# A change to a kernel

A Trainium2 kernel in raw Bass. Each change is traced through the code before it is run; then its result is given, and at the end why.

## The inputs

From the reference program:

~~~python
kernel_name = 'mk_conv_seq_d2_conv_nchw512_39b11b'
~~~

The reference program's inputs, by name, type and shape:

~~~text
x: float32 [8, 512, 32, 32]
L0_conv_norm_w: float32 [512]
L0_conv_norm_b: float32 [512]
L0_conv_qkv_w: float32 [1536, 512]
L0_conv_qkv_b: float32 [1536]
L0_conv_proj_w: float32 [512, 512]
L0_conv_proj_b: float32 [512]
L1_conv_gn_gamma: float32 [512]
L1_conv_gn_beta: float32 [512]
L1_conv_q_w: float32 [512, 512]
L1_conv_q_b: float32 [512]
L1_conv_k_w: float32 [512, 512]
L1_conv_k_b: float32 [512]
L1_conv_v_w: float32 [512, 512]
L1_conv_v_b: float32 [512]
L1_conv_proj_w: float32 [512, 512]
L1_conv_proj_b: float32 [512]
~~~

## The kernel

This version passes the check below. Parts that the changes do not touch are left out, as marked.

~~~python
from contextlib import ExitStack
import numpy as np
import concourse.bass as bass
from concourse import mybir
F32 = mybir.dt.float32
F16 = mybir.dt.float16
ALU = mybir.AluOpType
ACT = mybir.ActivationFunctionType
AX = mybir.AxisListType
ABSMAX = bass.bass_isa.ReduceOp.max
P = 128
B, C, T = 8, 512, 1024
CT = C // P
TT = T // P
HALF = 512
HEADS = 8
CH = C // HEADS
PAIRS = HEADS // 2
GROUP = C // 32
EPS0, EPS1 = 1e-5, 1e-6
WSC = 512.0
ZSC = 64.0
QSC = 1.0 / (WSC * ZSC * 2)
PSC = 4096.0
UNITS_PAIR = 2 * TT
UNITS0 = PAIRS * UNITS_PAIR
UNITS = UNITS0 + TT
QUARTERS = TT // 2
PV_PAIR = QUARTERS
PV0 = PAIRS * PV_PAIR
PVS = PV0 + 2 * QUARTERS
FILL = 6
G_PROJ0 = (PAIRS - 1) * FILL
G_PROJ1 = G_PROJ0 + CT
G_G = G_PROJ1 + CT
G_U = G_G + 2 * CT
G_NEXT = G_U + TT
GROUPS = G_NEXT + FILL
SPLITS = GROUPS - 2 * CT
STACK_INC = 4 * 16
V_INC = W_INC = 2 * 16
LAG0 = 3
PV_LAG = UNITS_PAIR // QUARTERS + LAG0
STEPS0 = UNITS_PAIR + PV_LAG + 1
AHEAD = 7
SLOTS = 4
def spread_chunks(first_step, per_step):
    steps, n = {}, 0
    for st, k in enumerate(per_step, first_step):
        steps[st] = [divmod(n + i, 4) for i in range(k)]
        n += k
    return steps
FILL_CHUNKS = spread_chunks(AHEAD, (2,) * 8 + (2, 2, 1, 1, 1, 1))
PROJ_CHUNKS = spread_chunks(17, (2, 2, 2, 2, 2, 3, 3))
NEXT_CHUNKS = spread_chunks(4, (4,) * FILL)
NEXT_AHEAD = {9: (0, 1), 10: (2,), 11: (3, 4, 5, 6)}
STEPS1 = TT + 4
def finished(chunks, st):
    return [j for j, i in chunks.get(st, ()) if i == 3]
def group_count(b, m):
    return b * GROUPS + (FILL + m + 1)
def split_count(b, m):
    return b * SPLITS + (FILL + (m if m < G_PROJ0 else m - 2 * CT) + 1)
def unit_count(b, n):
    return b * UNITS + (n + 1)
def staged_pv(b, v):
    return b * PVS + (v + 2)
def used_pv(b, v):
    return b * PVS + (v + 3)
def pair_unit(u):
    return (u % 4) // 2, 2 * (u // 4) + u % 2
def build(nc, x, w, y, consts, scratch, scratch_b):
    ctx = ExitStack()
    with ctx:
        def sb(name, cols, dt=F32):
            return ctx.enter_context(nc.sbuf_tensor(name, [P, cols], dt))
        def sem(name):
            return ctx.enter_context(nc.semaphore(name))
        def f16(ap):
            return ap.bitcast(F16)
        xin = sb("xin", CT * T)
        r2 = sb("x1_att", 2 * CT * T)
        r1 = sb("probs_t", 8192)
# ... lines 84 to 92 left out
        wm1 = sb("wm1", 2 * CT * C, F16)
        wu1 = sb("wu1", 2 * CT * C, F16)
# ... lines 95 to 97 left out
        small = sb("small", 160)
        xin_v = xin[:, :].rearrange("p (c t) -> p c t", c=CT)
# ... lines 100 to 119 left out
        wp0_v = wp0[:, :].rearrange("p (s c o) -> p s c o", s=2, c=CT)
        wm1_v = wm1[:, :].rearrange("p (s c o) -> p s c o", s=2, c=CT)
        wu1_v = wu1[:, :].rearrange("p (s c o) -> p s c o", s=2, c=CT)
        ident = cst[:, 0:P]
        gavg = cst[:, P:2 * P]
        w0t = r2[:, 0:6144].rearrange("p (c o) -> p c o", c=CT)
        wp0t = r2[:, 6144:8192].rearrange("p (c o) -> p c o", c=CT)
        wq1, wk1, wv1 = (r3[:, 2048 * i:2048 * i + 2048].rearrange("p (j c) -> p j c", j=CT) for i in range(3))
        m_raw = z0buf[:, 0:2048].rearrange("p (c o) -> p c o", c=CT)
        u_raw = z0buf[:, 2048:4096].rearrange("p (c o) -> p c o", c=CT)
        wp1t = globuf[:, :].rearrange("p (c o) -> p c o", c=CT)
        gain_row = stgbuf[:, 0:C]
        w0s = [f16(r1[:, 3072 * s:3072 * s + 3072]).rearrange("p (c n j o) -> p c n j o", c=CT, n=3, j=PAIRS)
               for s in range(2)]
        gain0, shift0 = vec[:, 0:4], vec[:, 4:8]
        bqkv, bp0_in = vec[:, 8:20], vec[:, 20:24]
        gain1, shift1 = vec[:, 24:28], vec[:, 28:32]
        bq1, bv1, bp1_in = vec[:, 32:36], vec[:, 36:40], vec[:, 40:44]
        b_qkv = small[:, 0:12]
        b_g = small[:, 12:16]
        b_out1 = small[:, 16:20]
        b_out0 = small[:, 20:24]
        tops = small[:, 24:28]
        inv = small[:, 28:32]
        exp_scale = small[:, 32:34]
        out_scale = small[:, 34:36]
        b_qk = small[:, 36:44].rearrange("p (n j) -> p n j", n=2)
        tmp = small[:, 52:76]
# ... lines 148 to 157 left out
        scores = ctx.enter_context(nc.psum_tensor("scores", [P, 2, 2, HALF], F32))
        trans = ctx.enter_context(nc.psum_tensor("transposed", [P, 2, T], F16))
        pv = ctx.enter_context(nc.psum_tensor("pv", [P, HALF], F32))
        proj = ctx.enter_context(nc.psum_tensor("proj", [P, HALF], F32))
        loaded0, loaded1, loadedv = sem("loaded0"), sem("loaded1"), sem("loadedv")
        bank_filled, bank_read = sem("bank_filled"), sem("bank_read")
        bias_sums, bias0_ready, bias_proj = sem("bias_sums"), sem("bias0_ready"), sem("bias_proj")
        tops_in, tops_out = sem("tops_in"), sem("tops_out")
        setup_chain = sem("setup_chain")
        w0_split, w0_stored = sem("w0_split"), sem("w0_stored")
        pvs_full, pvs_used = sem("pvs_full"), sem("pvs_used")
        with nc.Block() as block:
            @block.sync
            def _(sp):
                for dst, name in ((wq1, "q1"), (wk1, "k1"), (wv1, "v1"), (wp1t, "p1_t")):
                    sp.dma_start(dst, w[name].rearrange("(j p) c -> p j c", p=P)).then_inc(loaded1, 16)
                sp.dma_start(vec[:, 0:44], w["vectors"]).then_inc(loadedv, 16)
                sp.dma_start(cst[:, :], consts).then_inc(loadedv, 16)
                sp.dma_start(gain_row, w["gain1"].rearrange("(a n) -> a n", a=1).broadcast_to([P, C])).then_inc(loadedv, 16)
                for dst, name in ((w0t, "qkv_t"), (wp0t, "p0_t")):
                    sp.dma_start(dst, w[name].rearrange("(j p) c -> p j c", p=P)).then_inc(loaded0, 16)
                sp.wait_ge(w0_split, 1)
                for s in range(2):
                    for p in range(PAIRS + 1):
                        sp.dma_start(scratch[p, :, s * 1536:s * 1536 + 1536].rearrange("p (c n o) -> p c n o", c=CT, n=3),
                                     w0s[s][:, :, :, p % PAIRS, :]).then_inc(w0_stored, 16)
                for p in range(PAIRS + 1):
                    sp.dma_start(scratch_b[p], b_qk[:, :, p % PAIRS], allow_slow_non_contiguous=True).then_inc(w0_stored, 16)
                sp.wait_ge(w0_stored, 3 * (PAIRS + 1) * 16)
            @block.gpsimd
            def _(pool):
                nc.gpsimd.memset(neg_half, -0.5).then_inc(pvs_used, 2)
                pool.wait_ge(tops_in, 1)
                nc.gpsimd.partition_all_reduce(tops, tmp[:, 0:4], P, ABSMAX).then_inc(tops_out, 1)
            @block.tensor
            def _(pe):
                banks = [scores[:, k // 2, k % 2, :] for k in range(4)]
                fill = 0
                pe.wait_ge(loaded1, 4 * 16)
                for a_nat, b_v in ((wq1, wk1), (wv1, wp1t)):
                    for c in range(CT):
                        if fill >= 4:
                            pe.wait_ge(bank_read, fill - 3)
                        for k in range(CT):
                            last = nc.tensor.matmul(banks[fill % 4], a_nat[:, k, c * P:c * P + P], b_v[:, k, :],
                                                    start=(k == 0), stop=(k == CT - 1))
                        last.then_inc(bank_filled, 1)
                        fill += 1
                pe.wait_ge(loadedv, 3 * 16)
                pe.wait_ge(loaded0, 2 * 16)
                pe.wait_ge(bank_read, 2 * CT)
                for o in range(12):
                    for c in range(CT):
                        nc.tensor.matmul(proj[:, o:o + 1], w0t[:, c, o * P:o * P + P], shift0[:, c:c + 1],
                                         start=(c == 0), stop=(c == CT - 1))
                for o in range(CT):
                    cols = slice(o * P, o * P + P)
                    for k, (a, v) in enumerate([(m_raw, shift1), (wk1, bq1)]):
                        for c in range(CT):
                            nc.tensor.matmul(proj[:, 12 + o:13 + o], a[:, c, cols], v[:, c:c + 1],
                                             start=(k + c == 0), stop=(k == 1 and c == CT - 1))
                for o in range(CT):
                    cols = slice(o * P, o * P + P)
                    for k, (a, v) in enumerate([(u_raw, shift1), (wp1t, bv1)]):
                        for c in range(CT):
                            last = nc.tensor.matmul(proj[:, 16 + o:17 + o], a[:, c, cols], v[:, c:c + 1],
                                                    start=(k + c == 0), stop=(k == 1 and c == CT - 1))
                last.then_inc(bias_sums, 1)
                pe.wait_ge(bias0_ready, 1)
                for o in range(CT):
                    for c in range(CT):
                        last = nc.tensor.matmul(pv[:, o:o + 1], wp0t[:, c, o * P:o * P + P], b_qkv[:, 8 + c:9 + c],
                                                start=(c == 0), stop=(c == CT - 1))
                last.then_inc(bias_proj, 1)
            @block.scalar
            def _(act):
                banks = [scores[:, k // 2, k % 2, :] for k in range(4)]
                for n, d in enumerate([raw[:, c, :] for raw in (m_raw, u_raw) for c in range(CT)]):
                    act.wait_ge(bank_filled, n + 1)
                    nc.scalar.activation(d, banks[n % 4], ACT.Copy).then_inc(bank_read, 1)
                act.wait_ge(loadedv, 3 * 16)
                nc.scalar.activation(ident16[:, :], ident, ACT.Copy).then_inc(pvs_full, 1)
            @block.vector
            def _(dve):
                chain = 0
                def step(ins):
                    nonlocal chain
                    chain += 1
                    ins.then_inc(setup_chain, 1)
                    dve.wait_ge(setup_chain, chain)
                v = nc.vector
                dve.wait_ge(loadedv, 3 * 16)
                dve.wait_ge(bias_sums, 1)
                v.tensor_tensor(b_qkv, proj[:, 0:12], bqkv, ALU.add).then_inc(bias0_ready, 1)
                dve.wait_ge(bias0_ready, 1)
                step(v.tensor_tensor(b_g, proj[:, 12:16], gain1, ALU.mult))
                step(v.tensor_tensor(b_out1, proj[:, 16:20], bp1_in, ALU.add))
                for c in range(CT):
                    step(v.tensor_scalar(m_raw[:, c, :], m_raw[:, c, :], gain1[:, c:c + 1], None, ALU.mult))
                    step(v.tensor_tensor(m_raw[:, c, :], m_raw[:, c, :], gain_row, ALU.mult))
                    step(v.tensor_scalar(u_raw[:, c, :], u_raw[:, c, :], gain1[:, c:c + 1], None, ALU.mult))
                for c in range(CT):
                    step(v.tensor_reduce(tmp[:, 8 + c:9 + c], w0t[:, c, :], AX.X, ALU.max, apply_absolute_value=True))
                step(v.tensor_tensor(tmp[:, 8:12], tmp[:, 8:12], gain0, ALU.mult))
                step(v.tensor_reduce(tmp[:, 0:1], tmp[:, 8:12], AX.X, ALU.max, apply_absolute_value=True))
                step(v.tensor_reduce(tmp[:, 4:5], b_qkv, AX.X, ALU.max, apply_absolute_value=True))
                step(v.tensor_reduce(tmp[:, 1:2], wp0t, AX.XY, ALU.max, apply_absolute_value=True))
                step(v.tensor_reduce(tmp[:, 2:3], m_raw, AX.XY, ALU.max, apply_absolute_value=True))
                step(v.tensor_reduce(tmp[:, 5:6], b_g, AX.X, ALU.max, apply_absolute_value=True))
                step(v.tensor_reduce(tmp[:, 3:4], u_raw, AX.XY, ALU.max, apply_absolute_value=True))
                step(v.tensor_tensor(tmp[:, 0:1], tmp[:, 0:1], tmp[:, 4:5], ALU.max))
                v.tensor_tensor(tmp[:, 2:3], tmp[:, 2:3], tmp[:, 5:6], ALU.max).then_inc(tops_in, 1)
                dve.wait_ge(tops_out, 1)
                step(v.tensor_scalar(tops, tops, 1e-30, None, ALU.max))
                step(v.reciprocal(inv, tops))
                step(v.tensor_scalar(tmp[:, 0:4], inv, 0.5, None, ALU.mult))
                step(v.tensor_scalar(small[:, 36:44], b_qkv[:, 0:8], tmp[:, 0:1], None, ALU.mult))
                step(v.tensor_scalar(b_g, b_g, tmp[:, 2:3], None, ALU.mult))
                dve.wait_ge(bias_proj, 1)
                step(v.tensor_tensor(b_out0, pv[:, 0:4], bp0_in, ALU.add))
                step(v.tensor_tensor(tmp[:, 4:5], tops[:, 0:1], tops[:, 0:1], ALU.mult))
                step(v.tensor_scalar(exp_scale[:, 0:1], tmp[:, 4:5], 4.0 / CH ** 0.5, None, ALU.mult))
                step(v.tensor_scalar(exp_scale[:, 1:2], tops[:, 2:3], 2.0 / (ZSC * C ** 0.5), None, ALU.mult))
                step(v.tensor_tensor(tmp[:, 5:6], tops[:, 0:1], tops[:, 1:2], ALU.mult))
                step(v.tensor_scalar(out_scale[:, 0:1], tmp[:, 5:6], 2.0 / WSC, None, ALU.mult))
                step(v.tensor_scalar(out_scale[:, 1:2], tops[:, 3:4], 2.0 / PSC, None, ALU.mult))
                step(v.tensor_scalar(inv, inv, WSC, None, ALU.mult))
                step(v.tensor_scalar(tmp[:, 0:4], gain0, inv[:, 0:1], None, ALU.mult))
                for c in range(CT):
                    step(v.tensor_scalar(w0t[:, c, :], w0t[:, c, :], tmp[:, c:c + 1], None, ALU.mult))
                step(v.tensor_copy(w0s[0].rearrange("p c n j o -> p (c n j o)"), w0t.rearrange("p c o -> p (c o)")))
                v.tensor_tensor(w0s[1].rearrange("p c n j o -> p (c n j o)"), w0t.rearrange("p c o -> p (c o)"),
                                w0s[0].rearrange("p c n j o -> p (c n j o)"), ALU.subtract).then_inc(w0_split, 1)
                for k, (raw, pair) in enumerate(((wp0t, wp0_v), (m_raw, wm1_v), (u_raw, wu1_v))):
                    step(v.tensor_scalar(raw, raw, inv[:, k + 1:k + 2], None, ALU.mult))
                    step(v.tensor_copy(pair[:, 0], raw))
                    step(v.tensor_tensor(pair[:, 1], raw, pair[:, 0], ALU.subtract))
        x_loaded, y_stored = sem("x_loaded"), sem("y_stored")
        w_loaded = sem("w_loaded")
        stack_a, stack_b, v_moved = sem("stack_a"), sem("stack_b"), sem("v_moved")
        scores_done, neg_max_done, bias_done = sem("scores_done"), sem("neg_max_done"), sem("bias_done")
# ... lines 299 to 308 left out
        GN_CHAIN = 10
        def per_batch(eng, body):
            with eng.Fori(0, B - 1) as b:
                body(b, False)
            body(B - 1, True)
        def per_pair(eng, b, body):
            with eng.Fori(0, PAIRS - 1) as p:
                body(p, False)
            body(PAIRS - 1, True)
        def probs_t_of(u, s):
            head, tile = pair_unit(u)
            return probs_t[:, (u // 4) % 2, head, s, :, (tile % 2) * P:(tile % 2) * P + P]
        def free_within(v0):
            def free(u):
                return v0 + u // 4 - 1 if u % 4 == 0 and u >= 8 else None
            return free
        def free_across(v0):
            return lambda u: v0 - 1 if u == 0 else None
        def free_next_batch(v0):
            return lambda u: v0 if u == 2 else v0 - 2 if u == 0 else None
        def free1(v0, u):
            return v0 + 2 * (u // 2 - 1) if u % 2 == 0 and u >= 4 else None
        def free_nothing(u):
            return None
        def back(u):
            return SLOTS
        def back_first(u):
            return SLOTS if u >= SLOTS else None
        def back_next_batch(u):
            return 2 if u < 2 else SLOTS
        with nc.Block() as block:
            @block.sync
            def _(sp):
                def stacks_of(head, done):
                    rows = slice(head * CH, head * CH + CH)
                    low, high = slice(0, CH), slice(CH, P)
                    for dst, src in ((stacks[low, 1:3, head], qk_nat[rows, 1, :, :]),
                                     (stacks[high, 1:3, head], qk_nat[rows, 1, :, :]),
                                     (stacks[low, 0, head], qk_nat[rows, 0, 0, :]),
                                     (stacks[high, 0, head], qk_nat[rows, 0, 1, :])):
                        sp.dma_start(dst, src).then_inc(done, 16)
                def move_v(*halves):
                    for s in halves:
                        sp.dma_start(v_cur[:, s], v_nat[:, s]).then_inc(v_moved, 16)
                def load_x(b):
                    sp.dma_start(xin_v, x[b].rearrange("(c p) t -> p c t", p=P)).then_inc(x_loaded, 16)
                def load_w(p):
                    sp.dma_start(f16(wcurbuf[:, 0:1536]), scratch[p]).then_inc(w_loaded, 16)
                    sp.dma_start(b_cur, scratch_b[p]).then_inc(w_loaded, 16)
                load_x(0)
                load_w(0)
                sp.wait_ge(stg_used, 4)
                stacks_of(0, stack_a)
# ... lines 362 to 365 left out
                def batch(b, last):
                    def pair(p, last_pair):
                        bp = b * UNITS + p * UNITS_PAIR
                        if not last_pair:
# ... lines 370 to 383 left out
                    for q in range(QUARTERS):
# ... lines 385 to 391 left out
                        sp.dma_start(y[b].rearrange("(c p) t -> p c t", p=P)[:, :, cols], x1[:, :, cols])\
                          .then_inc(y_stored, 16)
                    if not last:
                        sp.wait_ge(stg_used, group_count(b, G_NEXT + 5))
                        load_w(1)
                        move_v(0)
                    sp.wait_ge(y_stored, (b * QUARTERS + QUARTERS) * 16)
                    if not last:
                        move_v(1)
                per_batch(sp, batch)
            @block.tensor
            def _(pe):
                THREE = ((0, 0), (0, 1), (1, 0))
                def products(out, terms, first, last):
                    for i, (lhs, rhs) in enumerate(terms):
                        for k, (a, c) in enumerate(THREE):
                            mm = nc.tensor.matmul(out, lhs(a), rhs(c), start=(first and i + k == 0),
                                                  stop=(last and i == len(terms) - 1 and k == 2))
                    return mm
                def group(out, terms):
                    return products(out, terms, True, True)
                def qkv_chunk(j, i):
                    if j < 4:
                        n, cols = (1, 0)[j // 2], slice((j % 2) * HALF, (j % 2) * HALF + HALF)
                        return products(proj[:, :], [(lambda s: w_cur[:, s, i, n, :], lambda s: z0[:, s, i, cols])],
                                        i == 0, i == 3)
                    rows = slice((4 * (j - 4) + i) * P, (4 * (j - 4) + i) * P + P)
                    return group(proj[:, i * P:i * P + P],
                                 [(lambda s, c=c: z0[:, s, c, rows], lambda s, c=c: w_cur[:, s, c, 2, :])
                                  for c in range(CT)])
                def qkv_chunks(chunks, count):
                    for j, i in chunks:
                        if i == 0:
                            pe.wait_ge(stg_full, count + j)
                        mm = qkv_chunk(j, i)
                        if i == 3:
                            mm.then_inc(group_done, 1)
                def transpose(n, slot, s, first=False):
                    ready, done, kept = ((hi_done, trans_hi, kept_hi), (lo_done, trans_lo, kept_lo))[s]
                    src = (probs_hi, probs_lo)[s]
                    if not first:
                        pe.wait_ge(kept, n - 1)
                    pe.wait_ge(ready, n)
                    for j in range(TT):
                        last = nc.tensor.transpose(trans[:, s, j * P:j * P + P], src[slot][:, j * P:j * P + P],
                                                   ident16[:, :])
                    last.then_inc(done, 1)
                def scores0(n0, st, moved, prologue=False):
                    head, tile = pair_unit(st)
# ... lines 441 to 451 left out
                def unit_step(n0, st, moved, prologue=False, between=lambda: None):
                    if st < UNITS_PAIR:
                        scores0(n0, st, moved, prologue)
                    u = st - LAG0
                    if 0 <= u < UNITS_PAIR:
                        transpose(n0 + (u + 1), u % SLOTS, 0, first=prologue and u == 0)
                    between()
                    if 0 <= u < UNITS_PAIR:
                        transpose(n0 + (u + 1), u % SLOTS, 1, first=prologue and u == 0)
                def gn_sums(n):
                    for k in range(2):
                        pe.wait_ge(gn_in, 2 * n + (k + 1))
                        nc.tensor.matmul(proj[:, k * CT:k * CT + CT], gavg,
                                         gn[:, 0, :] if k == 0 else gn[:, 3, :],
                                         start=True, stop=True).then_inc(gn_out, 1)
                gn_sums(0)
                pe.wait_ge(z_done0, CT)
# ... lines 469 to 479 left out
                def batch(b, last):
                    def pair(p, last_pair):
                        n0 = b * UNITS + p * UNITS_PAIR
                        v0 = b * PVS + p * PV_PAIR
                        m0 = b * GROUPS + p * FILL + FILL
                        moved = b * PAIRS + p + 1
                        def pv_chunk(st):
                            for q in range(QUARTERS):
                                j = st - (4 * q + PV_LAG)
                                if 0 <= j < 4:
# ... lines 490 to 503 left out
                                    if j == 3:
                                        mm.then_inc(pv_done, 1)
                        def fill(st):
                            pv_chunk(st)
                            if not last_pair:
# ... lines 509 to 527 left out
                    def out_proj_chunk(o, half, bank, i):
                        cols = slice(half * HALF, half * HALF + HALF)
                        return products(bank[:, :], [(lambda s: wp0_v[:, s, i, o * P:o * P + P],
                                                      lambda s: att[:, s, i, cols])], i == 0, i == 3)
# ... lines 532 to 606 left out
            @block.scalar
            def _(act):
                def exponentials(n, par, slot, layer, back):
                    act.wait_ge(bias_done, n)
                    if back is not None:
                        act.wait_ge(lo_done, n - back)
                    nc.scalar.activation(probs32[slot], scores[:, par, :, :].rearrange("p a t -> p (a t)"), ACT.Exp,
                                         bias=exp_bias[:, par:par + 1], scale=exp_scale[:, layer:layer + 1],
                                         accum_out=row_sum[:, par:par + 1]).then_inc(exp_done, 1)
                def rescale(n, par, slot):
                    act.wait_ge(inv_done, n)
                    nc.scalar.activation(probs32[slot], probs32[slot], ACT.Copy, scale=row_inv[:, par:par + 1])\
                      .then_inc(rescaled, 1)
                def keep_lo(n, dst, free):
                    act.wait_ge(trans_lo, n)
                    if free is not None:
                        act.wait_ge(pv_done, free)
                    nc.scalar.activation(dst, trans[:, 1, :].rearrange("p (j t) -> p j t", j=TT), ACT.Copy)\
                      .then_inc(kept_lo, 1)
                def unit_step(n0, st, free, back, between=lambda: None):
                    u = st - 1
                    if 0 <= u < UNITS_PAIR and u % 2 == 0:
                        rescale(n0 + (u + 1), 0, u % SLOTS)
                    if st < UNITS_PAIR:
                        exponentials(n0 + (st + 1), st % 2, st % SLOTS, 0, back(st))
                    between()
                    u = st - LAG0
                    if 0 <= u < UNITS_PAIR:
                        keep_lo(n0 + (u + 1), probs_t_of(u, 1), free(u))
                def stage(count, m, src, scale, bias, two_back=True):
                    act.wait_ge(group_done, count)
                    if two_back:
                        act.wait_ge(stg_used, count - 2)
                    if bias is None:
                        nc.scalar.activation(stg[:, m % 2, :], src, ACT.Copy, scale=scale).then_inc(stg_full, 1)
                    else:
                        nc.scalar.activation(stg[:, m % 2, :], src, ACT.Identity, scale=scale, bias=bias)\
                          .then_inc(stg_full, 1)
                def qkv_stage(count, j, two_back=True):
                    n = (1, 0)[j // 2] if j < 4 else None
                    bias = None if n is None else b_cur[:, n:n + 1]
                    stage(count, j, proj[:, :], QSC, bias, two_back)
                def normalise(src, count, first=False):
                    act.wait_ge(z_coef, count)
                    for half in range(2):
                        for c in range(CT):
                            if half == 1:
                                act.wait_ge(z_done0, (count - 1) * CT + (c + 1))
                            elif not first:
                                act.wait_ge(z_done1, (count - 2) * CT + (c + 1))
                            nc.scalar.activation(zst[:, c, :], src[:, c, half * HALF:half * HALF + HALF], ACT.Identity,
                                                 scale=gn[:, 8, c:c + 1], bias=gn[:, 9, c:c + 1]).then_inc(z32_done, 1)
                act.wait_ge(x_loaded, 16)
                normalise(xin_v, 1, first=True)
                for j in range(FILL):
# ... lines 662 to 664 left out
                def batch(b, last):
                    def pair(p, last_pair):
                        n0 = b * UNITS + p * UNITS_PAIR
                        v0 = b * PVS + p * PV_PAIR
                        m0 = b * GROUPS + p * FILL + FILL
                        def others(st):
                            for q in range(QUARTERS):
                                if st == 4 * q + PV_LAG + 3:
                                    act.wait_ge(pv_done, v0 + (q + 1))
                                    act.wait_ge(pvs_used, v0 + (q + 1))
                                    nc.scalar.activation(pvs[:, q % 2, 0:256], pv[:, 0:256], ACT.Copy, scale=1.0 / PSC)\
# ... lines 676 to 737 left out
                def row_max(n, par, layer):
                    dve.wait_ge(scores_done, n)
                    v.tensor_reduce(neg_max[:, par:par + 1], scores[:, par, :, :], AX.XY, ALU.max, negate=True)\
                     .then_inc(neg_max_done, 1)
                    dve.wait_ge(neg_max_done, n)
                    v.tensor_scalar(exp_bias[:, par:par + 1], neg_max[:, par:par + 1], exp_scale[:, layer:layer + 1],
                                    None, ALU.mult).then_inc(bias_done, 1)
                def row_inverse(n, par):
                    dve.wait_ge(exp_done, n)
                    v.tensor_scalar(row_scaled[:, par:par + 1], row_sum[:, par:par + 1], 1.0 / PSC, None, ALU.mult)\
                     .then_inc(sum_scaled, 1)
                    dve.wait_ge(sum_scaled, n)
                    v.reciprocal(row_inv[:, par:par + 1], row_scaled[:, par:par + 1]).then_inc(inv_done, 1)
                def split(n, h, par, slot, back):
                    if par == 1:
                        dve.wait_ge(inv_done, n)
                        v.tensor_scalar(probs32[slot], probs32[slot], row_inv[:, par:par + 1], None, ALU.mult)\
                         .then_inc(rescaled_odd, 1)
                        dve.wait_ge(rescaled_odd, h)
                    else:
                        dve.wait_ge(rescaled, h)
                    if back is not None:
                        dve.wait_ge(trans_hi, n - back)
                    v.tensor_copy(probs_hi[slot], probs32[slot]).then_inc(hi_done, 1)
                def keep_hi(n, dst, free):
                    dve.wait_ge(trans_hi, n)
                    if free is not None:
                        dve.wait_ge(pv_done, free)
                    v.tensor_copy(dst, trans[:, 0, :].rearrange("p (j t) -> p j t", j=TT)).then_inc(kept_hi, 1)
                def unit_step(n0, h0, st, free, back):
                    if 0 <= st - 1 < UNITS_PAIR:
                        row_inverse(n0 + st, (st - 1) % 2)
                    if st < UNITS_PAIR:
                        row_max(n0 + (st + 1), st % 2, 0)
                    if 0 <= st - 1 < UNITS_PAIR:
                        split(n0 + st, h0 + ((st - 1) // 2 + 1), (st - 1) % 2, (st - 1) % SLOTS, back(st - 1))
                    u = st - LAG0
                    if 0 <= u < UNITS_PAIR:
                        keep_hi(n0 + (u + 1), probs_t_of(u, 0), free(u))
                def group_hi(dst, m, count):
                    dve.wait_ge(stg_full, count)
                    v.tensor_copy(dst, stg[:, m % 2, :]).then_inc(stg_hi, 1)
                def qkv_hi(j, count):
                    if j < 4:
                        cols = slice((j % 2) * HALF, (j % 2) * HALF + HALF)
                        group_hi(qk_nat[:, (1, 0)[j // 2], 0, cols], j, count)
                    else:
                        group_hi(v_nat[:, 0, 4 * (j - 4):4 * (j - 4) + 4, :].rearrange("p j c -> p (j c)"), j, count)
                def stats(src, c, half):
                    v.bn_stats(gn_stats[:, c * 12 + half * 6:c * 12 + half * 6 + 6],
                               src[:, c, half * HALF:half * HALF + HALF]).then_inc(gn_chain, 1)
# ... lines 789 to 791 left out
                    def step(ins):
                        done[0] += 1
                        ins.then_inc(gn_chain, 1)
                        dve.wait_ge(gn_chain, base + done[0])
# ... lines 796 to 819 left out
                def norm_split(dst, k):
                    for half in range(2):
                        cols = slice(half * HALF, half * HALF + HALF)
                        for c in range(CT):
                            n = k * 2 * CT + (half * CT + c + 1)
                            dve.wait_ge(z32_done, n)
                            v.tensor_copy(dst[:, 0, c, cols], zst[:, c, :]).then_inc(z_hi, 1)
                            if half == 0:
                                dve.wait_ge(z_hi, n)
                                v.tensor_tensor(dst[:, 1, c, cols], zst[:, c, :], dst[:, 0, c, cols], ALU.subtract)\
                                 .then_inc(z_done0, 1)
                def all_stats(src):
                    for c in range(CT):
                        for half in range(2):
                            stats(src, c, half)
# ... lines 835 to 904 left out
                def group_lo(lo, hi, m, count):
                    pool.wait_ge(stg_hi, count)
                    g.tensor_tensor(lo, stg[:, m % 2, :], hi, ALU.subtract).then_inc(stg_used, 1)
                def qkv_lo(j, count):
                    if j < 4:
                        n, cols = (1, 0)[j // 2], slice((j % 2) * HALF, (j % 2) * HALF + HALF)
                        group_lo(qk_nat[:, n, 1, cols], qk_nat[:, n, 0, cols], j, count)
                    else:
                        rows = slice(4 * (j - 4), 4 * (j - 4) + 4)
                        group_lo(v_nat[:, 1, rows, :].rearrange("p j c -> p (j c)"),
                                 v_nat[:, 0, rows, :].rearrange("p j c -> p (j c)"), j, count)
                def residual0(b, m, c, half):
                    pool.wait_ge(stg_full, group_count(b, m))
                    cols = slice(half * HALF, half * HALF + HALF)
                    g.tensor_tensor(x1[:, c, cols], stg[:, m % 2, :], xin_v[:, c, cols], ALU.add).then_inc(stg_used, 1)
                def rough_rsqrt(k):
                    pool.wait_ge(pow_in, k + 1)
                    g.tensor_tensor(gn[:, 5, :], gn[:, 4, :], neg_half, ALU.pow).then_inc(pow_out, 1)
                def split_lo(n, slot, back):
                    pool.wait_ge(hi_done, n)
                    if back is not None:
                        pool.wait_ge(trans_lo, n - back)
                    g.tensor_tensor(probs_lo[slot], probs32[slot], probs_hi[slot], ALU.subtract).then_inc(lo_done, 1)
                def unit_step(n0, st, back):
                    if 0 <= st - 1 < UNITS_PAIR:
                        split_lo(n0 + st, (st - 1) % SLOTS, back(st - 1))
                def norm_lo(dst, k):
                    for c in range(CT):
                        pool.wait_ge(z_hi, k * 2 * CT + (CT + c + 1))
                        g.tensor_tensor(dst[:, 1, c, HALF:T], zst[:, c, :], dst[:, 0, c, HALF:T], ALU.subtract)\
                         .then_inc(z_done1, 1)
# ... lines 936 to 996 left out
_VECTORS = ("L0_conv_norm_w", "L0_conv_norm_b", "L0_conv_qkv_b", "L0_conv_proj_b", "L1_conv_gn_gamma",
            "L1_conv_gn_beta", "L1_conv_q_b", "L1_conv_v_b", "L1_conv_proj_b")
def kernel(**inputs):
# ... lines 1000 to 1004 left out
    def by_kind(a):
        a = np.asarray(a)
        return a.reshape(HEADS, 3, CH, -1).swapaxes(0, 1).reshape(a.shape)
# ... lines 1008 to 1022 left out
    ap = {k: nc.dram_tensor(k, list(a.shape), F32, kind="ExternalInput").ap() for k, a in arrays.items()}
    y = nc.dram_tensor("y", [B, C, T], F32, kind="ExternalOutput").ap()
    scratch = nc.dram_tensor("w_pairs", [PAIRS + 1, P, 2 * CT * 3 * P], F16).ap()
    scratch_b = nc.dram_tensor("b_pairs", [PAIRS + 1, P, 2], F32).ap()
# ... lines 1027 to 1030 left out
~~~

## The check

Each version is built for the chip and then run in the instruction-level simulator with its race detector on. The run must end, and the outputs must be finite and agree with the reference within bounds. A version can fail by a data race, a semaphore race, a deadlock, NaN or inf, wrong values, a read of memory that it has not written, or a refusal by the build. The simulator fills memory that was never written with NaN and refuses most reads of bytes that still belong to an earlier tile.

## Change 1, to the kernel above

~~~diff
--- before.py
+++ after.py
@@ -131,6 +131,8 @@
         gain_row = stgbuf[:, 0:C]
         w0s = [f16(r1[:, 3072 * s:3072 * s + 3072]).rearrange("p (c n j o) -> p c n j o", c=CT, n=3, j=PAIRS)
                for s in range(2)]
+        wp0_scaled = r1[:, 6144:8192].rearrange("p (c o) -> p c o", c=CT)
+        m_gained, u_gained = (wide[:, :].bitcast(F32).rearrange("p (c o) -> p c o", c=CT) for wide in (wm1, wu1))
         gain0, shift0 = vec[:, 0:4], vec[:, 4:8]
         bqkv, bp0_in = vec[:, 8:20], vec[:, 20:24]
         gain1, shift1 = vec[:, 24:28], vec[:, 28:32]
@@ -159,24 +161,34 @@
         trans = ctx.enter_context(nc.psum_tensor("transposed", [P, 2, T], F16))
         pv = ctx.enter_context(nc.psum_tensor("pv", [P, HALF], F32))
         proj = ctx.enter_context(nc.psum_tensor("proj", [P, HALF], F32))
-        loaded0, loaded1, loadedv = sem("loaded0"), sem("loaded1"), sem("loadedv")
+        loaded_qk, loaded_vp, loadedv = sem("loaded_qk"), sem("loaded_vp"), sem("loadedv")
+        loaded_w0, loaded_wp0 = sem("loaded_w0"), sem("loaded_wp0")
         bank_filled, bank_read = sem("bank_filled"), sem("bank_read")
-        bias_sums, bias0_ready, bias_proj = sem("bias_sums"), sem("bias0_ready"), sem("bias_proj")
+        bias_sums0, bias_sums1, bias0_ready, bias_proj = (sem("bias_sums0"), sem("bias_sums1"), sem("bias0_ready"),
+                                                          sem("bias_proj"))
+        factor0_ready, factor1_ready = sem("factor0_ready"), sem("factor1_ready")
+        w_scaled, hi_for_pool, lo_by_pool = sem("w_scaled"), sem("hi_for_pool"), sem("lo_by_pool")
         tops_in, tops_out = sem("tops_in"), sem("tops_out")
         setup_chain = sem("setup_chain")
         w0_split, w0_stored = sem("w0_split"), sem("w0_stored")
+        x_loaded = sem("x_loaded")
         pvs_full, pvs_used = sem("pvs_full"), sem("pvs_used")
         with nc.Block() as block:
             @block.sync
             def _(sp):
-                for dst, name in ((wq1, "q1"), (wk1, "k1"), (wv1, "v1"), (wp1t, "p1_t")):
-                    sp.dma_start(dst, w[name].rearrange("(j p) c -> p j c", p=P)).then_inc(loaded1, 16)
+                def load_weights(dst, name, done):
+                    sp.dma_start(dst, w[name].rearrange("(j p) c -> p j c", p=P)).then_inc(done, 16)
+                load_weights(wq1, "q1", loaded_qk)
+                load_weights(wk1, "k1", loaded_qk)
                 sp.dma_start(vec[:, 0:44], w["vectors"]).then_inc(loadedv, 16)
                 sp.dma_start(cst[:, :], consts).then_inc(loadedv, 16)
                 sp.dma_start(gain_row, w["gain1"].rearrange("(a n) -> a n", a=1).broadcast_to([P, C])).then_inc(loadedv, 16)
-                for dst, name in ((w0t, "qkv_t"), (wp0t, "p0_t")):
-                    sp.dma_start(dst, w[name].rearrange("(j p) c -> p j c", p=P)).then_inc(loaded0, 16)
-                sp.wait_ge(w0_split, 1)
+                load_weights(w0t, "qkv_t", loaded_w0)
+                load_weights(wv1, "v1", loaded_vp)
+                load_weights(wp1t, "p1_t", loaded_vp)
+                load_weights(wp0t, "p0_t", loaded_wp0)
+                sp.dma_start(xin_v, x[0].rearrange("(c p) t -> p c t", p=P)).then_inc(x_loaded, 16)
+                sp.wait_ge(w0_split, CT)
                 for s in range(2):
                     for p in range(PAIRS + 1):
                         sp.dma_start(scratch[p, :, s * 1536:s * 1536 + 1536].rearrange("p (c n o) -> p c n o", c=CT, n=3),
@@ -188,41 +200,45 @@
             def _(pool):
                 nc.gpsimd.memset(neg_half, -0.5).then_inc(pvs_used, 2)
                 pool.wait_ge(tops_in, 1)
-                nc.gpsimd.partition_all_reduce(tops, tmp[:, 0:4], P, ABSMAX).then_inc(tops_out, 1)
+                nc.gpsimd.partition_all_reduce(tops[:, 0:2], tmp[:, 0:2], P, ABSMAX).then_inc(tops_out, 1)
+                pool.wait_ge(hi_for_pool, 1)
+                nc.gpsimd.tensor_tensor(wp0_v[:, 1], wp0_scaled, wp0_v[:, 0], ALU.subtract).then_inc(lo_by_pool, 1)
+                pool.wait_ge(tops_in, 2)
+                nc.gpsimd.partition_all_reduce(tops[:, 2:4], tmp[:, 2:4], P, ABSMAX).then_inc(tops_out, 1)
+                pool.wait_ge(hi_for_pool, 2)
+                nc.gpsimd.tensor_tensor(wu1_v[:, 1], u_raw, wu1_v[:, 0], ALU.subtract).then_inc(lo_by_pool, 1)
             @block.tensor
             def _(pe):
                 banks = [scores[:, k // 2, k % 2, :] for k in range(4)]
-                fill = 0
-                pe.wait_ge(loaded1, 4 * 16)
-                for a_nat, b_v in ((wq1, wk1), (wv1, wp1t)):
-                    for c in range(CT):
-                        if fill >= 4:
-                            pe.wait_ge(bank_read, fill - 3)
+                def product(a_nat, b_v, fills):
+                    for c, fill in enumerate(fills):
+                        if fill >= CT:
+                            pe.wait_ge(bank_read, fill - CT + 1)
                         for k in range(CT):
-                            last = nc.tensor.matmul(banks[fill % 4], a_nat[:, k, c * P:c * P + P], b_v[:, k, :],
+                            last = nc.tensor.matmul(banks[fill % CT], a_nat[:, k, c * P:c * P + P], b_v[:, k, :],
                                                     start=(k == 0), stop=(k == CT - 1))
                         last.then_inc(bank_filled, 1)
-                        fill += 1
+                def vector_sums(col, pairs):
+                    for o in range(CT):
+                        for k, (a, v) in enumerate(pairs):
+                            for c in range(CT):
+                                last = nc.tensor.matmul(proj[:, col + o:col + o + 1], a[:, c, o * P:o * P + P],
+                                                        v[:, c:c + 1], start=(k + c == 0),
+                                                        stop=(k == len(pairs) - 1 and c == CT - 1))
+                    return last
+                pe.wait_ge(loaded_qk, 2 * 16)
+                product(wq1, wk1, range(CT))
                 pe.wait_ge(loadedv, 3 * 16)
-                pe.wait_ge(loaded0, 2 * 16)
+                pe.wait_ge(loaded_w0, 16)
+                for n in range(3):
+                    last = vector_sums(CT * n, [(w0t[:, :, n * C:n * C + C], shift0)])
+                last.then_inc(bias_sums0, 1)
+                pe.wait_ge(loaded_vp, 2 * 16)
+                product(wv1, wp1t, range(CT, 2 * CT))
                 pe.wait_ge(bank_read, 2 * CT)
-                for o in range(12):
-                    for c in range(CT):
-                        nc.tensor.matmul(proj[:, o:o + 1], w0t[:, c, o * P:o * P + P], shift0[:, c:c + 1],
-                                         start=(c == 0), stop=(c == CT - 1))
-                for o in range(CT):
-                    cols = slice(o * P, o * P + P)
-                    for k, (a, v) in enumerate([(m_raw, shift1), (wk1, bq1)]):
-                        for c in range(CT):
-                            nc.tensor.matmul(proj[:, 12 + o:13 + o], a[:, c, cols], v[:, c:c + 1],
-                                             start=(k + c == 0), stop=(k == 1 and c == CT - 1))
-                for o in range(CT):
-                    cols = slice(o * P, o * P + P)
-                    for k, (a, v) in enumerate([(u_raw, shift1), (wp1t, bv1)]):
-                        for c in range(CT):
-                            last = nc.tensor.matmul(proj[:, 16 + o:17 + o], a[:, c, cols], v[:, c:c + 1],
-                                                    start=(k + c == 0), stop=(k == 1 and c == CT - 1))
-                last.then_inc(bias_sums, 1)
+                vector_sums(12, [(m_raw, shift1), (wk1, bq1)])
+                vector_sums(16, [(u_raw, shift1), (wp1t, bv1)]).then_inc(bias_sums1, 1)
+                pe.wait_ge(loaded_wp0, 16)
                 pe.wait_ge(bias0_ready, 1)
                 for o in range(CT):
                     for c in range(CT):
@@ -232,11 +248,21 @@
             @block.scalar
             def _(act):
                 banks = [scores[:, k // 2, k % 2, :] for k in range(4)]
-                for n, d in enumerate([raw[:, c, :] for raw in (m_raw, u_raw) for c in range(CT)]):
-                    act.wait_ge(bank_filled, n + 1)
-                    nc.scalar.activation(d, banks[n % 4], ACT.Copy).then_inc(bank_read, 1)
+                def keep_product(raw, fills):
+                    for c, fill in enumerate(fills):
+                        act.wait_ge(bank_filled, fill + 1)
+                        nc.scalar.activation(raw[:, c, :], banks[fill % CT], ACT.Copy).then_inc(bank_read, 1)
+                keep_product(m_raw, range(CT))
                 act.wait_ge(loadedv, 3 * 16)
                 nc.scalar.activation(ident16[:, :], ident, ACT.Copy).then_inc(pvs_full, 1)
+                act.wait_ge(factor0_ready, 1)
+                for c in range(CT):
+                    nc.scalar.activation(w0t[:, c, :], w0t[:, c, :], ACT.Copy, scale=tmp[:, 12 + c:13 + c]).then_inc(w_scaled, 1)
+                keep_product(u_raw, range(CT, 2 * CT))
+                nc.scalar.activation(wp0_scaled, wp0t, ACT.Copy, scale=inv[:, 1:2]).then_inc(w_scaled, 1)
+                act.wait_ge(factor1_ready, 1)
+                nc.scalar.activation(u_raw, u_gained, ACT.Copy, scale=inv[:, 3:4]).then_inc(w_scaled, 1)
+                nc.scalar.activation(m_raw, m_gained, ACT.Copy, scale=inv[:, 2:3]).then_inc(w_scaled, 1)
             @block.vector
             def _(dve):
                 chain = 0
@@ -246,53 +272,68 @@
                     ins.then_inc(setup_chain, 1)
                     dve.wait_ge(setup_chain, chain)
                 v = nc.vector
+                def top(dst, src, axes):
+                    step(v.tensor_reduce(dst, src, axes, ALU.max, apply_absolute_value=True))
                 dve.wait_ge(loadedv, 3 * 16)
-                dve.wait_ge(bias_sums, 1)
+                dve.wait_ge(loaded_w0, 16)
+                for c in range(CT):
+                    top(tmp[:, 8 + c:9 + c], w0t[:, c, :], AX.X)
+                step(v.tensor_tensor(tmp[:, 8:12], tmp[:, 8:12], gain0, ALU.mult))
+                top(tmp[:, 0:1], tmp[:, 8:12], AX.X)
+                dve.wait_ge(loaded_wp0, 16)
+                top(tmp[:, 1:2], wp0t, AX.XY)
+                dve.wait_ge(bias_sums0, 1)
                 v.tensor_tensor(b_qkv, proj[:, 0:12], bqkv, ALU.add).then_inc(bias0_ready, 1)
                 dve.wait_ge(bias0_ready, 1)
+                top(tmp[:, 4:5], b_qkv, AX.X)
+                v.tensor_tensor(tmp[:, 0:1], tmp[:, 0:1], tmp[:, 4:5], ALU.max).then_inc(tops_in, 1)
+                dve.wait_ge(tops_out, 1)
+                step(v.tensor_scalar(tops[:, 0:2], tops[:, 0:2], 1e-30, None, ALU.max))
+                step(v.reciprocal(tmp[:, 4:6], tops[:, 0:2]))
+                step(v.tensor_scalar(inv[:, 0:2], tmp[:, 4:6], WSC, None, ALU.mult))
+                v.tensor_scalar(tmp[:, 12:16], gain0, inv[:, 0:1], None, ALU.mult).then_inc(factor0_ready, 1)
+                step(v.tensor_scalar(tmp[:, 16:17], tmp[:, 4:5], 0.5, None, ALU.mult))
+                step(v.tensor_scalar(small[:, 36:44], b_qkv[:, 0:8], tmp[:, 16:17], None, ALU.mult))
+                step(v.tensor_tensor(tmp[:, 6:8], tops[:, 0:2], tops[:, 0:1].broadcast_to([P, 2]), ALU.mult))
+                step(v.tensor_scalar(exp_scale[:, 0:1], tmp[:, 6:7], 4.0 / CH ** 0.5, None, ALU.mult))
+                step(v.tensor_scalar(out_scale[:, 0:1], tmp[:, 7:8], 2.0 / WSC, None, ALU.mult))
+                for c in range(CT):
+                    hi, lo = (w0s[k][:, c].rearrange("p n j o -> p (n j o)") for k in range(2))
+                    dve.wait_ge(w_scaled, c + 1)
+                    step(v.tensor_copy(hi, w0t[:, c, :]))
+                    v.tensor_tensor(lo, w0t[:, c, :], hi, ALU.subtract).then_inc(w0_split, 1)
+                for c in range(CT):
+                    dve.wait_ge(bank_read, c + 1)
+                    step(v.scalar_tensor_tensor(m_gained[:, c, :], m_raw[:, c, :], gain1[:, c:c + 1], gain_row,
+                                                ALU.mult, ALU.mult))
+                top(tmp[:, 2:3], m_gained, AX.XY)
+                for c in range(CT):
+                    dve.wait_ge(bank_read, CT + c + 1)
+                    step(v.tensor_scalar(u_gained[:, c, :], u_raw[:, c, :], gain1[:, c:c + 1], None, ALU.mult))
+                top(tmp[:, 3:4], u_gained, AX.XY)
+                dve.wait_ge(w_scaled, CT + 1)
+                v.tensor_copy(wp0_v[:, 0], wp0_scaled).then_inc(hi_for_pool, 1)
+                dve.wait_ge(bias_sums1, 1)
                 step(v.tensor_tensor(b_g, proj[:, 12:16], gain1, ALU.mult))
                 step(v.tensor_tensor(b_out1, proj[:, 16:20], bp1_in, ALU.add))
-                for c in range(CT):
-                    step(v.tensor_scalar(m_raw[:, c, :], m_raw[:, c, :], gain1[:, c:c + 1], None, ALU.mult))
-                    step(v.tensor_tensor(m_raw[:, c, :], m_raw[:, c, :], gain_row, ALU.mult))
-                    step(v.tensor_scalar(u_raw[:, c, :], u_raw[:, c, :], gain1[:, c:c + 1], None, ALU.mult))
-                for c in range(CT):
-                    step(v.tensor_reduce(tmp[:, 8 + c:9 + c], w0t[:, c, :], AX.X, ALU.max, apply_absolute_value=True))
-                step(v.tensor_tensor(tmp[:, 8:12], tmp[:, 8:12], gain0, ALU.mult))
-                step(v.tensor_reduce(tmp[:, 0:1], tmp[:, 8:12], AX.X, ALU.max, apply_absolute_value=True))
-                step(v.tensor_reduce(tmp[:, 4:5], b_qkv, AX.X, ALU.max, apply_absolute_value=True))
-                step(v.tensor_reduce(tmp[:, 1:2], wp0t, AX.XY, ALU.max, apply_absolute_value=True))
-                step(v.tensor_reduce(tmp[:, 2:3], m_raw, AX.XY, ALU.max, apply_absolute_value=True))
-                step(v.tensor_reduce(tmp[:, 5:6], b_g, AX.X, ALU.max, apply_absolute_value=True))
-                step(v.tensor_reduce(tmp[:, 3:4], u_raw, AX.XY, ALU.max, apply_absolute_value=True))
-                step(v.tensor_tensor(tmp[:, 0:1], tmp[:, 0:1], tmp[:, 4:5], ALU.max))
+                top(tmp[:, 5:6], b_g, AX.X)
                 v.tensor_tensor(tmp[:, 2:3], tmp[:, 2:3], tmp[:, 5:6], ALU.max).then_inc(tops_in, 1)
-                dve.wait_ge(tops_out, 1)
-                step(v.tensor_scalar(tops, tops, 1e-30, None, ALU.max))
-                step(v.reciprocal(inv, tops))
-                step(v.tensor_scalar(tmp[:, 0:4], inv, 0.5, None, ALU.mult))
-                step(v.tensor_scalar(small[:, 36:44], b_qkv[:, 0:8], tmp[:, 0:1], None, ALU.mult))
-                step(v.tensor_scalar(b_g, b_g, tmp[:, 2:3], None, ALU.mult))
+                dve.wait_ge(tops_out, 2)
+                step(v.tensor_scalar(tops[:, 2:4], tops[:, 2:4], 1e-30, None, ALU.max))
+                step(v.reciprocal(tmp[:, 4:6], tops[:, 2:4]))
+                v.tensor_scalar(inv[:, 2:4], tmp[:, 4:6], WSC, None, ALU.mult).then_inc(factor1_ready, 1)
+                step(v.tensor_scalar(tmp[:, 17:18], tmp[:, 4:5], 0.5, None, ALU.mult))
+                step(v.tensor_scalar(b_g, b_g, tmp[:, 17:18], None, ALU.mult))
+                step(v.tensor_scalar(exp_scale[:, 1:2], tops[:, 2:3], 2.0 / (ZSC * C ** 0.5), None, ALU.mult))
+                step(v.tensor_scalar(out_scale[:, 1:2], tops[:, 3:4], 2.0 / PSC, None, ALU.mult))
+                dve.wait_ge(w_scaled, CT + 2)
+                v.tensor_copy(wu1_v[:, 0], u_raw).then_inc(hi_for_pool, 1)
+                dve.wait_ge(w_scaled, CT + 3)
+                step(v.tensor_copy(wm1_v[:, 0], m_raw))
+                step(v.tensor_tensor(wm1_v[:, 1], m_raw, wm1_v[:, 0], ALU.subtract))
                 dve.wait_ge(bias_proj, 1)
-                step(v.tensor_tensor(b_out0, pv[:, 0:4], bp0_in, ALU.add))
-                step(v.tensor_tensor(tmp[:, 4:5], tops[:, 0:1], tops[:, 0:1], ALU.mult))
-                step(v.tensor_scalar(exp_scale[:, 0:1], tmp[:, 4:5], 4.0 / CH ** 0.5, None, ALU.mult))
-                step(v.tensor_scalar(exp_scale[:, 1:2], tops[:, 2:3], 2.0 / (ZSC * C ** 0.5), None, ALU.mult))
-                step(v.tensor_tensor(tmp[:, 5:6], tops[:, 0:1], tops[:, 1:2], ALU.mult))
-                step(v.tensor_scalar(out_scale[:, 0:1], tmp[:, 5:6], 2.0 / WSC, None, ALU.mult))
-                step(v.tensor_scalar(out_scale[:, 1:2], tops[:, 3:4], 2.0 / PSC, None, ALU.mult))
-                step(v.tensor_scalar(inv, inv, WSC, None, ALU.mult))
-                step(v.tensor_scalar(tmp[:, 0:4], gain0, inv[:, 0:1], None, ALU.mult))
-                for c in range(CT):
-                    step(v.tensor_scalar(w0t[:, c, :], w0t[:, c, :], tmp[:, c:c + 1], None, ALU.mult))
-                step(v.tensor_copy(w0s[0].rearrange("p c n j o -> p (c n j o)"), w0t.rearrange("p c o -> p (c o)")))
-                v.tensor_tensor(w0s[1].rearrange("p c n j o -> p (c n j o)"), w0t.rearrange("p c o -> p (c o)"),
-                                w0s[0].rearrange("p c n j o -> p (c n j o)"), ALU.subtract).then_inc(w0_split, 1)
-                for k, (raw, pair) in enumerate(((wp0t, wp0_v), (m_raw, wm1_v), (u_raw, wu1_v))):
-                    step(v.tensor_scalar(raw, raw, inv[:, k + 1:k + 2], None, ALU.mult))
-                    step(v.tensor_copy(pair[:, 0], raw))
-                    step(v.tensor_tensor(pair[:, 1], raw, pair[:, 0], ALU.subtract))
-        x_loaded, y_stored = sem("x_loaded"), sem("y_stored")
+                v.tensor_tensor(b_out0, pv[:, 0:4], bp0_in, ALU.add)
+        y_stored = sem("y_stored")
         w_loaded = sem("w_loaded")
         stack_a, stack_b, v_moved = sem("stack_a"), sem("stack_b"), sem("v_moved")
         scores_done, neg_max_done, bias_done = sem("scores_done"), sem("neg_max_done"), sem("bias_done")
@@ -355,7 +396,6 @@
                 def load_w(p):
                     sp.dma_start(f16(wcurbuf[:, 0:1536]), scratch[p]).then_inc(w_loaded, 16)
                     sp.dma_start(b_cur, scratch_b[p]).then_inc(w_loaded, 16)
-                load_x(0)
                 load_w(0)
                 sp.wait_ge(stg_used, 4)
                 stacks_of(0, stack_a)
~~~

### Trace

1. Hunks in order.
 - Views: `wp0_scaled` on `r1[:, 6144:8192]`; `m_gained`, `u_gained` as F32 views of `wm1`, `wu1`.
 - Semaphores: load semaphores split in four; `bias_sums0/1`, `factor0_ready`, `factor1_ready`, `w_scaled`, `hi_for_pool`, `lo_by_pool` added; `x_loaded` hoisted.
 - SP: loads reordered, the load of `x[0]` moved in, `w0_split` awaited at CT.
 - Pool: two half reductions and two fp16 low parts.
 - PE: q/k product, `proj` columns 0:12, v/p product, columns 12:20, then `pv`.
 - ACT: evacuations plus four scalings of `w0t`, then of `wp0t`, `u`, `m`.
 - DVE: new order, with split maxima and factors.
 - Second block: `load_x(0)` and the `x_loaded` creation removed.

2. Views. `w0s[1]` ends at column 3072+3072 = 6144 of `r1`, which has 8192 columns, so `wp0_scaled` takes the free 2048. `wm1` has 2·4·512 = 4096 F16 = 2048 F32 columns, exactly CT·C. `tmp` is `small[:, 52:76]`, 24 columns, and index 17 is its highest new use. All fit.

3. Loads. `loaded_qk` and `loaded_vp` get 2·16 each and are awaited at 32; `loaded_w0` and `loaded_wp0` get 16 each. Each wait asks for the full total, so no partial DMA can meet it. ACT reads `wp0t` without waiting on `loaded_wp0`; does anything order that? ACT first passes `factor0_ready`, which DVE raises after its own `dve.wait_ge(loaded_wp0, 16)`. Ordered.

4. x load. `x_loaded` now rises to 16 in the first block, and ACT still does `act.wait_ge(x_loaded, 16)` before `normalise`. Only one load of batch 0 remains, so later totals keep their values. `xin` has its own `sb("xin", CT * T)`; the DVE wait for its statistics lies in left-out lines and is untouched by the diff.

5. PE and ACT by hand. Product 1 uses fills 0..3, and `fill >= CT` is false for each. PE then forms `proj` 0:12 and raises `bias_sums0`. Product 2 uses fills 4..7 and waits for `bank_read` 1..4, which ACT gives in `keep_product(m_raw, range(CT))` before any other wait on factors. ACT then waits for `factor0_ready`, which needs `bias_sums0`, DVE and the first Pool reduction, but nothing of product 2. ACT then drains fills 4..7, making `bank_read` 8. No cycle here.

6. `proj` bank. DVE reads `proj[:, 0:12]` after `bias_sums0`, while PE later writes columns 12:20 of the same bank. The Trainium skill's PSUM page makes two engines in one bank and quadrant a collision even at different columns. Can `vector_sums(12, ...)` start during the read? PE first waits `bank_read, 2 * CT`. Counts 5..8 come from ACT after `factor0_ready`, which DVE raises after `dve.wait_ge(bias0_ready, 1)`, and that count is the read's own completion. The read is finished. DVE next reads `proj` after `bias_sums1`, when PE moves to `pv`; `pv` is read after `bias_proj`.

7. Flags and columns. For n=0,1,2 and o=0..3 the output column is 4n+o and the weight column n·512+o·128, which is 128·(4n+o), as before. `start` falls on k+c==0 and groups run one after another, so a cleared bit costs no unfinished sum. `vector_sums(12)` sees `m_raw` before the gain, as the old code did, because the gained values now go to other bytes.

8. DVE first half. Maxima of `w0t` go to `tmp` 8..11, times `gain0`, reduced to `tmp` 0, merged with the `b_qkv` maximum. `tops_in` reaches 1; Pool reduces columns 0:2; DVE waits `tops_out` 1. Then `tmp` 4:6 is 1/tops, `inv` 0:2 is WSC/tops, `tmp` 12:16 is the row factor. `tmp` 16 is 0.5/tops0, matching the old bias factor. `tmp` 6 is tops0² and `tmp` 7 is tops0·tops1, matching both scales. The broadcast operand has step zero on the free dimension and lies in the same partitions.

9. `w0t` scaling. Could ACT overwrite it while PE or DVE reads? PE's reads end by `bias_sums0`; DVE's are stepped; both precede `factor0_ready`. `w_scaled` is raised by ACT alone: 1..4 for `w0t`, 5 `wp0`, 6 `u`, 7 `m`. DVE waits c+1, CT+1, CT+2, CT+3, in that mapping. Each lo raises `w0_split`, four in all, and SP waits CT. The flattening of `n j o` over 1536 columns per c agrees with the old whole-tensor copy. `b_qk` was stepped before that.

10. DVE second half. `m_gained[c]` waits `bank_read` c+1, `u_gained[c]` waits CT+c+1; the last is 8. The product `m_raw * gain1 * gain_row` equals the old pair of steps. PE may read `m_raw` at the same time, but both only read. DVE waits `w_scaled` 5 before `bias_sums1`; ACT reaches 5 without `factor1_ready`, so there is no cycle.

11. Pool order. Pool waits `tops_in` 1, `hi_for_pool` 1, `tops_in` 2, `hi_for_pool` 2; DVE raises them in that sequence. `wp0_scaled` is complete before `hi_for_pool` 1 through `w_scaled` 5. Pool touches SBUF only. Second reduction: `tmp` 2 carries `b_g`, `tmp` 3 was stepped, and DVE waits `tops_out` 2 before reading `tops[:, 2:4]`.

12. In-place reuse of `wm1`/`wu1`. Does the hi part overwrite gained values still being read? `wu1_v[:, 0]` waits for `w_scaled` 6, after ACT consumed `u_gained`; `wm1_v` waits for 7. ACT writes `u_raw`, `m_raw` after `factor1_ready`, which follows `bias_sums1`, so PE's reads are over. DVE's reads of the raw tensors were stepped earlier. The low part of `u` is Pool's, after `hi_for_pool` 2, hence also after the gained read.

13. End of the block. `lo_by_pool` is awaited by nobody, and the last `b_out0` write has no increment. Pool's late read of `u_raw` in `z0buf` meets DVE's `norm_split` of the next block if `z0` lies there. Those aliases are left out. What closes it is the boundary between two `nc.Block()` bodies, if that holds all engines; the printed code does not show it. For `b_out0`, DVE is a FIFO queue by the Trainium skill's PSUM page, and ACT's later staging follows DVE work such as `z_done0`. For `wp0_v`, PE's first use follows Pool's later signals such as `lo_done`. The `z0buf` read is the one access with no printed semaphore.

14. Legality. `scalar_tensor_tensor` has two F32 SBUF inputs starting at partition 0 and a [P,1] scalar. ACT Copy with a [P,1] scale appears in `rescale`. Pool subtraction of F32 and F16 into F16 is the form of `group_lo`. Nothing is refused on printed facts.

15. Weighing. No cycle, count error or changed value was found. The riskiest new access is PE's write to `proj` 12:20 beside DVE's read, closed by `pe.wait_ge(bank_read, 2 * CT)`. The remaining doubt is Pool's unawaited `u_raw` read across the block boundary, where a race would be the failure. The forecast is a pass.

Verdict before the run: it passes the check (chance of passing: 86 in 100).

### Result

The version passed the check.

## Why change 1 passed

A near version failed with a data race:

~~~text
RaceCondition: Single-core race (core 0)
WRITE(wm1) without proper synchronization with prior op READ(wm1) which is Activation instruction #18, but this WRITE is only synchronized with Activation instructions through #16.
Prior Instruction I-293 : ACT Activation out=[dt.float32@z0_set+1024:[[4096, 128], [1, 512]]] in=[dt.float32@wm1_set+1024:[[2048, 128], [1, 512]], 0, dt.float32@small_set+30:[[160, 128], [1, 1]], 0] func=ActivationFunctionType.Copy  update:S[w_scaled]++1
[cut]
~~~

From that version to this one:

~~~diff
--- before.py
+++ after.py
@@ -263,6 +263,5 @@
                 act.wait_ge(factor1_ready, 1)
                 nc.scalar.activation(u_raw, u_gained, ACT.Copy, scale=inv[:, 3:4]).then_inc(w_scaled, 1)
-                for c in range(CT):
-                    nc.scalar.activation(m_raw[:, c, :], m_gained[:, c, :], ACT.Copy, scale=inv[:, 2:3]).then_inc(w_scaled, 1)
+                nc.scalar.activation(m_raw, m_gained, ACT.Copy, scale=inv[:, 2:3]).then_inc(w_scaled, 1)
             @block.vector
             def _(dve):
@@ -330,8 +329,7 @@
                 dve.wait_ge(w_scaled, CT + 2)
                 v.tensor_copy(wu1_v[:, 0], u_raw).then_inc(hi_for_pool, 1)
-                for c in range(CT):
-                    dve.wait_ge(w_scaled, CT + 3 + c)
-                    step(v.tensor_copy(wm1_v[:, 0, c], m_raw[:, c, :]))
-                    step(v.tensor_tensor(wm1_v[:, 1, c], m_raw[:, c, :], wm1_v[:, 0, c], ALU.subtract))
+                dve.wait_ge(w_scaled, CT + 3)
+                step(v.tensor_copy(wm1_v[:, 0], m_raw))
+                step(v.tensor_tensor(wm1_v[:, 1], m_raw, wm1_v[:, 0], ALU.subtract))
                 dve.wait_ge(bias_proj, 1)
                 v.tensor_tensor(b_out0, pv[:, 0:4], bp0_in, ALU.add)
~~~

The tightest place is the reuse of `wm1`. `m_gained` is an F32 view, so chunk c fills F32 columns 512c to 512c+511. `wm1_v[:, 1]` starts at F16 column 2048, which is F32 column 1024, the first column of chunk 2. One chunk's low part therefore lands on a different chunk's gained values.

The version keeps this right with one activation, `nc.scalar.activation(m_raw, m_gained, ACT.Copy, ...)`, and `dve.wait_ge(w_scaled, CT + 3)`. Count 7 means all four chunks have been read before either half of `wm1_v` is written.

The near version scaled chunk by chunk and waited `CT + 3 + c`. At c = 0, count 7 covered only the first chunk's activation, while `wm1_v[:, 1, c]` wrote F32 columns 1024 to 1279. The message names the prior read at `wm1_set+1024`, 512 wide, which is chunk 2, Activation #18, with the write synchronized only through #16. Counting activations, #16 is chunk 0 and #18 is chunk 2. The writing instruction is not printed; the c = 0 subtraction is the likely one.

The deciding rule comes from the code's layout and the message: a wait must cover every read of the bytes overwritten, not just the reads of the same index.

The trace in hindsight. Step 12 decided it: it asked whether the parts overwrite gained values still being read, and closed with `wm1_v` waiting for 7. It did not work out that the low half starts on chunk 2, which is why a per-chunk wait would fail. Step 15 ranked the `proj` write as riskiest; the near run failed at `wm1` instead. Step 13's doubt about Pool's `u_raw` read across the two blocks is settled for the simulator by the clean run; it rested on left-out aliases and on an assumed barrier between blocks. Chip behaviour of that boundary is not run.

To carry over. When a split result is written over a wider-typed view of the same buffer, compute in bytes which source chunks each half overwrites, and check that the wait covers the reads of all those chunks, not only the chunk with the same index.
